# A change to a kernel

A Trainium2 kernel in raw Bass. Each change is traced through the code before it is run; then its result is given, and at the end why.

## The inputs

From the reference program:

~~~python
kernel_name = 'mk_hybrid_d2_jaxref_r8_9a4760'
~~~

The reference program's inputs, by name, type and shape:

~~~text
L0_attn_a_x: float32 [2, 512, 512]
L0_attn_a_Wq_d: float32 [512, 12]
L0_attn_a_bq_d: float32 [12]
L0_attn_a_W_qk: float32 [12, 128]
L0_attn_a_b_qk: float32 [128]
L0_attn_a_Wkv_d: float32 [512, 4]
L0_attn_a_bkv_d: float32 [4]
L0_attn_a_Wv_u: float32 [4, 512]
L0_attn_a_bv_u: float32 [512]
L0_attn_a_Wo: float32 [512, 512]
L0_attn_a_bo: float32 [512]
L0_attn_b_Wq: float32 [4096, 512]
L0_attn_b_Wkr: float32 [512, 512]
L0_attn_b_Wdk: float32 [512, 512]
L0_attn_b_Wupk: float32 [512, 512]
L0_attn_b_Wupv: float32 [1024, 512]
L0_attn_b_Wo: float32 [512, 4096]
L0_ffn_weight: float32 [512, 512]
L0_ffn_bias: float32 [512]
L0_ffn_lora_A: float32 [3, 16, 512]
L0_ffn_lora_B: float32 [3, 512, 16]
L0_ffn_lora_start_indices: int32 [4]
L1_attn_a_wq_a: float32 [192, 512]
L1_attn_a_q_norm_w: float32 [192]
L1_attn_a_wq_b: float32 [6144, 192]
L1_attn_a_wkv_a: float32 [128, 512]
L1_attn_a_kv_norm_w: float32 [64]
L1_attn_a_wkv_b: float32 [8192, 64]
L1_attn_a_wo: float32 [512, 4096]
L1_attn_b_qkv_w: float32 [512, 1536]
L1_attn_b_qkv_b: float32 [1536]
L1_attn_b_out_w: float32 [512, 512]
L1_attn_b_out_b: float32 [512]
L1_ffn_W_base: float32 [512, 512]
L1_ffn_b_base: float32 [512]
L1_ffn_W_router: float32 [8, 512]
L1_ffn_A: float32 [8, 16, 512]
L1_ffn_B: float32 [8, 512, 16]
~~~

## The kernel

This version passes the check below. Parts that the changes do not touch are left out, as marked.

~~~python
from contextlib import ExitStack
import numpy as np
import concourse.bass as bass
from concourse import mybir
F32 = mybir.dt.float32
F32R = mybir.dt.float32r
BF16 = mybir.dt.bfloat16
I32 = mybir.dt.int32
U16 = mybir.dt.uint16
U32 = mybir.dt.uint32
ALU = mybir.AluOpType
ACT = mybir.ActivationFunctionType
AX = mybir.AxisListType
P = 128
BATCH, SEQ, DIM = 2, 512, 512
# ... lines 16 to 18 left out
HEADS = 32
# ... lines 20 to 26 left out
class Names:
    def __init__(self, nc, ctx, prefix):
        self.nc, self.ctx, self.prefix, self.sems = nc, ctx, prefix, []
        ctx.callback(self.release)
    def sb(self, name, shape, dt=F32):
        return self.ctx.enter_context(self.nc.sbuf_tensor(f"{self.prefix}_{name}", shape, dt))
    def early(self, name, shape, dt=F32):
        with self.nc.sbuf_tensor(f"{self.prefix}_{name}", shape, dt) as buffer:
            return buffer
    def ps(self, name, shape, dt=F32):
        return self.ctx.enter_context(self.nc.psum_tensor(f"{self.prefix}_{name}", shape, dt))
# ... lines 38 to 43 left out
def load_block(nc, m, d):
    ADAPTERS, STARTS = 3, 4
    AR = 16 * ADAPTERS
    with ExitStack() as ctx:
        n = Names(nc, ctx, "load")
        starts_i = n.sb("starts_i", [AR, STARTS], I32)
        starts, adapter_of_row = n.sb("starts", [AR, STARTS]), n.sb("adapter_of_row", [AR, 1])
        begun, count = n.sb("begun", [AR, BATCH, STARTS]), n.sb("count", [AR, BATCH])
        clipped, chosen, used = [n.sb(k, [AR, BATCH]) for k in ("clipped", "chosen", "used")]
        loaded, s_starts, s_gate, s_eps = [n.sem(k) for k in ("loaded", "starts", "gate", "eps")]
        block = ctx.enter_context(nc.Block())
        @block.sync
        def _(sp):
            sp.dma_start(starts_i[:, :], d["lora_starts"].partition_broadcast(AR)).then_inc(s_starts, 16)
            sp.dma_start(adapter_of_row[:, :], d["adapter_of_row"]).then_inc(s_starts, 16)
            sp.dma_start(m.x[:, :, :], d["x"].rearrange("b (t p) c -> p (b t) c", p=P)).then_inc(loaded, 16)
            sp.dma_start(m.ident[:, :], d["ident"]).then_inc(loaded, 16)
            sp.dma_start(m.ident16[:, :].bitcast(U16), d["ident16"]).then_inc(loaded, 16)
            sp.dma_start(m.mask[:, :, :].bitcast(U16), d["mask"]).then_inc(loaded, 16)
            sp.wait_ge(loaded, 64)
# ... lines 64 to 83 left out
def layernorm_block(nc, m, prefix):
    with ExitStack() as ctx:
# ... lines 86 to 89 left out
        std = n.sb("std", [P, TILES])
        rstd = n.sb("rstd", [P, TILES])
        xn = n.sb("xn", [P, 2, DIM])
        turned = [n.ps(f"turned{i}", [P, KT, P]) for i in range(2)]
        s_stats, s_aggr, s_var, s_std, s_rstd = [n.sem(k) for k in ("stats", "aggr", "var", "std", "rstd")]
        s_xn, s_turned, s_hi, s_lo = [n.sem(k) for k in ("xn", "turned", "hi", "lo")]
        block = ctx.enter_context(nc.Block())
        @block.vector
        def _(dve):
            for t in range(TILES):
                dve.bn_stats(stats[:, t, :], m.x[:, t, :]).then_inc(s_stats, 1)
            for t in range(TILES):
                dve.wait_ge(s_stats, t + 1)
# ... lines 103 to 184 left out
def ffn0_chain(nc, m, d, prefix, project=None):
# ... lines 186 to 188 left out
    with ExitStack() as ctx:
# ... lines 190 to 214 left out
        banks = 1 if project else 2
        xT_hi, xT_lo = n.sb("xT_hi", [P, 2, KT, P], F32R), n.sb("xT_lo", [P, 2, KT, P], F32R)
        first, second = Norm(n, "first", banks), Norm(n, "second", banks)
        y = [n.ps(f"y{i}", [P, DIM]) for i in range(2)]
        s_load, s_ones, s_bias, s_blo, s_parts, s_y, s_x = [
            n.sem(k) for k in ("load", "ones", "bias", "bias_lo", "bias_parts", "y", "x")]
        block = ctx.enter_context(nc.Block())
        whole = lambda w: w.rearrange("p k o -> p (k o)")
        def delta_bank(c):
            return (delta, y[0], y[1])[c][:, :] if c < 3 else delta[:, :]
        @block.sync
        def _(sp):
            sp.dma_start(bias[:, :], d["ffn0_bias"].unsqueeze(0)).then_inc(s_load, 16)
# ... lines 228 to 241 left out
        def _(pool):
            pool.memset(ones[:, :], 1.0).then_inc(s_ones, 1)
# ... lines 244 to 259 left out
        def _(act):
            def bias_hi():
                act.wait_ge(s_ones, 1)
                act.activation(ones_r[:, :], ones[:, :], ACT.Copy).then_inc(s_ones, 1)
# ... lines 264 to 412 left out
        def _(pe):
# ... lines 414 to 444 left out
            def linear(t):
                b = t // QT
                if t % QT == 0:
                    if project:
                        pe.wait_ge(s_wlo, KT * (b + 1))
                    elif b == 0:
                        for loaded in m.s_merged:
                            pe.wait_ge(loaded, 16)
# ... lines 453 to 464 left out
                if t == 0:
                    pe.wait_ge(s_ones, 2)
# ... lines 467 to 497 left out
def ffn1_chain(nc, m, d, prefix, project=False):
# ... lines 499 to 505 left out
    with ExitStack() as ctx:
# ... lines 507 to 537 left out
        turned = n.ps("turned", [P, HALF, P])
        y = [n.ps(f"y{i}", [P, DIM]) for i in range(3)]
        s_whi, s_wlo, s_wahi, s_walo, s_wbhi, s_wblo = [n.sem(k) for k in ("whi", "wlo", "wahi", "walo", "wbhi", "wblo")]
        s_load, s_ones, s_bias, s_blo, s_parts = [n.sem(k) for k in ("load", "ones", "bias", "bias_lo", "bias_parts")]
        s_proj, s_routed, s_route, s_gap, s_ratio, s_weighted, s_turned, s_thi, s_tlo, s_y, s_x = [
            n.sem(k) for k in ("proj", "routed", "route", "gap", "ratio", "weighted", "turned", "thi", "tlo", "y", "x")]
        block = ctx.enter_context(nc.Block())
        half = lambda x, q: x[:, HALF * q:HALF * (q + 1)]
        final = lambda xnT, t: xnT[:, :, bass.ts(t, P)]
        @block.sync
        def _(sp):
            sp.dma_start(bias[:, :], d["ffn1_bias"].unsqueeze(0)).then_inc(s_load, 16)
            sp.dma_start(expert_no[:, :], d["expert_no"].partition_broadcast(P)).then_inc(s_load, 16)
# ... lines 551 to 563 left out
        def _(pool):
            pool.memset(ones[:, :], 1.0).then_inc(s_ones, 1)
# ... lines 566 to 568 left out
        def _(act):
# ... lines 570 to 578 left out
            def bias_hi():
                act.wait_ge(s_ones, 1)
                act.activation(ones_r[:, :], ones[:, :], ACT.Copy).then_inc(s_ones, 1)
# ... lines 582 to 818 left out
        def _(pe):
# ... lines 820 to 856 left out
            def base(t):
                if t >= 3:
                    pe.wait_ge(s_x, t - 2)
                for k in range(KT):
                    if t == 0:
                        pe.wait_ge(s_wlo, k + 1)
                    mm3(pe, y[t % 3][:, :], pair(xT_hi, xT_lo, slice(None), t, k), pair(w_hi, w_lo, slice(None), k),
# ... lines 864 to 872 left out
            def experts(t):
                if t == 0:
                    pe.wait_ge(s_wblo, 1)
                    pe.wait_ge(s_ones, 2)
# ... lines 877 to 879 left out
                mm3(pe, y[t % 3][:, :], pair(weightedT_hi, weightedT_lo, slice(None), t), (wb_hi[:, :], wb_lo[:, :]),
# ... lines 881 to 1065 left out
class TwoPassUnits(Units):
    def __init__(self, n, fills, together, vdim, probsT_odd):
# ... lines 1068 to 1077 left out
        self.s_scores, self.s_max, self.s_maxT, self.s_shifted, self.s_by_key, self.s_exp = [
            n.sem(k) for k in ("scores", "max", "maxT", "shifted", "by_key", "exp")]
        self.s_fill, self.s_lo, self.s_recip = [n.sem(k) for k in ("fill", "outlo", "recip")]
    def pe_start(self, pe):
        for s in (self.s_scores, self.s_maxT, self.s_by_key, self.s_fill):
# ... lines 1083 to 1099 left out
    def score_by_key(self, pe, i, b, u, keys, rows):
# ... lines 1101 to 1103 left out
        pe.matmul(self.by_key[u % 2][:, :], keys, self.shifted[rows, b, :, :].rearrange("p t q -> p (t q)"),
                  start=True, stop=True).then_inc(self.s_by_key, 1)
# ... lines 1106 to 1116 left out
    def exponential(self, act, i, b, u, fill):
        act.wait_ge(self.s_by_key, done(self.of(i, b, u)))
# ... lines 1119 to 1121 left out
def attn0a_block(nc, m, d, prefix):
    QLAT, KVLAT, HD = 12, 4, 16
    ROWS = 3 * KVLAT
    MAX_ROW, GROUP = ROWS, 32
    G, TURNS = 4, HEADS // 4
    STEPS = TURNS * BATCH
    N = BATCH * SEQ
    NG, NU = 8, QT * G
    fills = [("Q", 0)]
    for step in range(STEPS + 1):
        if step >= 1:
            fills.append(("M", step - 1))
        if step + 1 < STEPS:
# ... lines 1135 to 1137 left out
    fills.append(("T", STEPS - 1))
    FILL = {f: at + 1 for at, f in enumerate(fills)}
    with ExitStack() as ctx:
# ... lines 1141 to 1167 left out
        s_out_bias, s_biased = n.sem("out_bias"), n.sem("biased")
        s_load, s_ones, s_hi, s_lo, s_lat, s_latev, s_kmix, s_vps, s_v = [
            n.sem(k) for k in ("load", "ones", "hi", "lo", "lat", "latev", "kmix", "vps", "vready")]
        s_aux, s_qpart, s_q, s_shifted = [n.sem(k) for k in ("aux", "qpart", "q", "shifted")]
        s_by_query, s_max, s_by_key, s_exp = [n.sem(k) for k in ("by_query", "max", "by_key", "exp")]
        s_pv, s_osb, s_recip, s_out = [n.sem(k) for k in ("pv", "osb", "recip", "tokens")]
        block = ctx.enter_context(nc.Block())
        LOADS = 6
        aux_flat = aux[:, :, :].rearrange("p t q -> p (t q)")
        @block.sync
        def _(sp):
            for dst, name in ((down[:, :, :], "a0_down"), (down_bias[:, :], "a0_down_bias"), (wqk[:, :], "a0_wqk"),
                              (wv[32:32 + KVLAT, :], "a0_wv"), (row_kind[:, :], "a0_row_kind")):
                src = d[name].rearrange("(k p) o -> p k o", p=P) if name == "a0_down" else d[name]
                sp.dma_start(dst, src).then_inc(s_load, 16)
# ... lines 1183 to 1193 left out
        def _(pool):
            pool.memset(negmax[:, :, :, :], 0.0).then_inc(s_ones, 1)
            pool.memset(values[:, :, :, HD:2 * HD], 0.0).then_inc(s_ones, 1)
            pool.wait_ge(s_ones, 2)
            pool.memset(values[:, :, :, HD:HD + 1], 1.0).then_inc(s_ones, 1)
# ... lines 1199 to 1202 left out
        def _(act):
# ... lines 1204 to 1220 left out
            def exponential(step, u):
                kt, j = divmod(u, G)
                act.wait_ge(s_by_key, NU * step + u + 1)
# ... lines 1224 to 1233 left out
            for step in range(STEPS + 2):
                for g in range(NG):
                    if g == 0 and step >= 2:
                        exponential(step - 2, NU - 2)
                        exponential(step - 2, NU - 1)
                    if g >= 1 and 1 <= step <= STEPS:
# ... lines 1240 to 1243 left out
                    if g == 3 and step + 1 < STEPS:
                        signed_queries(step + 1)
        @block.vector
        def _(dve):
# ... lines 1248 to 1274 left out
            def shift(step):
                dve.wait_ge(s_aux, FILL["M", step])
                if step >= 2:
                    dve.wait_ge(s_by_key, NU * (step - 1))
# ... lines 1279 to 1290 left out
            dve.wait_ge(s_ones, 3)
            for step in range(STEPS + 2):
                for g in range(NG):
                    if step < STEPS:
                        maximum(step, g)
                    if g == 0 and 1 <= step <= STEPS:
                        shift(step - 1)
                    if g == 3 and step + 1 < STEPS:
# ... lines 1299 to 1302 left out
        def _(pe):
            pe.wait_ge(s_lo, 1)
            for g in range(4):
                if g >= 2:
                    pe.wait_ge(s_latev, g - 1)
                for k in range(KT):
                    last = mm3(pe, proj[g % 2], pair(down_hi, down_lo, slice(None), k, bass.ts(g // 2, P)),
                               pair(m.xnT_hi, m.xnT_lo, slice(None), k, bass.ts(g % 2, SEQ)),
# ... lines 1311 to 1314 left out
            for t in range(TILES):
                if t >= 2:
                    pe.wait_ge(s_v, t - 1)
                mm3(pe, proj[t % 2], pair(lat_hi, lat_lo, slice(32, 32 + KVLAT), bass.ts(t, P)),
                    pair(wv_hi, wv_lo, slice(32, 32 + KVLAT)), start=True, stop=True).then_inc(s_vps, 1)
# ... lines 1320 to 1324 left out
            def project_queries(step):
                turn, b = divmod(step, BATCH)
                aux_free(("Q", step))
                mm3(pe, aux_flat, pair(wqk_hi, wqk_lo, slice(None), bass.ts(turn, P)),
                    pair(lat_hi, lat_lo, slice(0, QLAT + 1), bass.ts(b, SEQ)), start=True, stop=True).then_inc(s_aux, 1)
# ... lines 1330 to 1335 left out
            def scores(step, g):
# ... lines 1337 to 1342 left out
                for e in range(2):
                    rows = slice(GROUP * (2 * a + e), GROUP * (2 * a + e + 1))
# ... lines 1345 to 1347 left out
            def scores_by_key(step, u):
                kt, j = divmod(u, G)
                b = step % BATCH
                if NU * step + u >= 2:
                    pe.wait_ge(s_exp, NU * step + u - 1)
                if u == 0:
                    pe.wait_ge(s_shifted, step + 1)
                rows = slice(GROUP * j, GROUP * (j + 1))
                pe.matmul(by_key[u % 2][:, :], keys[rows, bass.ts(b * QT + kt, P)], shifted[rows, step % 2, :],
                          start=True, stop=True).then_inc(s_by_key, 1)
            def times_v(step, kt):
                turn, b = divmod(step, BATCH)
                pe.wait_ge(s_exp, NU * step + G * (kt + 1))
# ... lines 1361 to 1377 left out
            pe.wait_ge(s_ones, 3)
            for step in range(STEPS + 2):
                for g in range(NG):
                    if step < STEPS:
                        scores(step, g)
                    if g == 0 and step >= 2:
                        scores_by_key(step - 2, NU - 2)
                        scores_by_key(step - 2, NU - 1)
                    if g >= 1 and 1 <= step <= STEPS:
                        scores_by_key(step - 1, 2 * g - 2)
                        scores_by_key(step - 1, 2 * g - 1)
                    if g == 0 and 1 <= step <= STEPS:
# ... lines 1390 to 1392 left out
                    if g in (4, 6) and 1 <= step <= STEPS:
                        times_v(step - 1, (g - 4) // 2)
                    if g == 2 and step + 1 < STEPS:
# ... lines 1396 to 1398 left out
def attn0b_block(nc, m, d, prefix):
    G, TURNS, HD, ROT = 4, 8, 128, 64
    filled = list(m.pre_count)
    PAIRS = 2
# ... lines 1403 to 1418 left out
        at, p = divmod(r, PAIRS)
        i, t = divmod(at, TILES)
        return at, i, t // QT, t % QT, p
    with ExitStack() as ctx:
# ... lines 1423 to 1426 left out
        with ExitStack() as first:
            take_sb = lambda name, shape, dt=F32: first.enter_context(nc.sbuf_tensor(f"{prefix}_{name}", shape, dt))
# ... lines 1429 to 1446 left out
        q_raw = n.sb("q_raw", [P, SEQ])
# ... lines 1448 to 1452 left out
        NB = len(proj)
# ... lines 1454 to 1459 left out
        s_kload = [n.sem("kload0"), n.sem("kload1")]
        s_vload = [n.sem("vload0"), n.sem("vload1")]
        s_wq, s_wo, s_wqhi, s_wqlo, s_wohi, s_wolo = [n.sem(k) for k in ("wq", "wo", "wqhi", "wqlo", "wohi", "wolo")]
        s_c, s_e, s_rope, s_qadd, s_qhi, s_qlo, s_x = [n.sem(k) for k in ("c", "e", "rope", "qadd", "qhi", "qlo", "x")]
        s_scores, s_max, s_exp, s_recip, s_scaled, s_turned, s_pv, s_ohi, s_olo = [
            n.sem(k) for k in ("scores", "max", "exp", "recip", "scaled", "turned", "pv", "ohi", "olo")]
        s_copied = [n.sem("copied_first"), n.sem("copied_second")]
        s_raw = n.sem("raw")
        block = ctx.enter_context(nc.Block())
        def query_bank(c):
            return proj[c] if c < NB else aux[:, :]
        ROT_BLOCKS = [f for f in kinds if f[0] in "RN"]
        PART = {f: at for at, f in enumerate(ROT_BLOCKS)}
        def weights_of(f):
            return 2 + 2 * (f[1] // 8) if f[0] == "V" else {"D": 0, "R": 1, "N": 3}[f[0]]
# ... lines 1475 to 1518 left out
        def _(pool):
# ... lines 1520 to 1550 left out
            def load_keys(i, b):
                if i >= 1:
                    pool.wait_ge(s_scores, PAIRS * (TILES * (i - 1) + QT * (b + 1)))
                for kT, keys in ((kT_hi, keys_hi), (kT_lo, keys_lo)):
                    pool.dma_start(kT[:, b, :], keys[i].rearrange("s h r t -> (s h r) t")[:, bass.ts(b, SEQ)]).then_inc(
                        s_kload[b], 16)
# ... lines 1557 to 1590 left out
        def _(act):
# ... lines 1592 to 1599 left out
            def latent_hi(x):
                mt, b = divmod(x, BATCH)
                act.wait_ge(s_proj, PROJ["D", x] + 1)
                act.activation(cT_hi[:, mt, bass.ts(b, SEQ)], proj[PROJ["D", x] % NB], ACT.Copy).then_inc(s_chi, 1)
            def key_hi(f):
# ... lines 1605 to 1608 left out
                else:
                    act.wait_ge(s_proj, PROJ[f] + 1)
                    full = proj[PROJ[f] % NB]
# ... lines 1612 to 1614 left out
            def value(x):
# ... lines 1616 to 1618 left out
                act.activation(v_out[:, x % 2, :], proj[PROJ["V", x] % NB], ACT.Copy).then_inc(s_v, 1)
# ... lines 1620 to 1674 left out
            def query_out(c):
# ... lines 1676 to 1678 left out
                act.activation(q_raw[:, :], query_bank(c), ACT.Copy).then_inc(s_raw, 1)
# ... lines 1680 to 1707 left out
        def _(dve):
# ... lines 1709 to 1713 left out
            def latent_lo(x):
                mt, b = divmod(x, BATCH)
                dve.wait_ge(s_chi, x + 1)
                dve.tensor_tensor(cT_lo[:, mt, bass.ts(b, SEQ)], proj[PROJ["D", x] % NB],
                                  cT_hi[:, mt, bass.ts(b, SEQ)].bitcast(F32), ALU.subtract).then_inc(s_clo, 1)
            def rotate_key(f):
                at = PART[f]
                x = proj[PROJ[f] % NB]
# ... lines 1722 to 1725 left out
                for into, of in ((slice(0, 64), slice(64, P)), (slice(64, P), slice(0, 64))):
                    dve.tensor_tensor(by_sin[into, at % 2, :], x[of], sin_k[of, :], ALU.mult).then_inc(s_krot, 1)
            def key_lo(f):
                at = PART[f]
                full = by_cos[:, at % 2, :] if f[0] == "R" else proj[PROJ[f] % NB]
# ... lines 1731 to 1757 left out
            def rotate(c):
# ... lines 1759 to 1761 left out
                x = q_raw[:, :]
                dve.tensor_tensor(q_cos[:, c % 2, :], x, cos_q[:, :], ALU.mult).then_inc(s_rope, 1)
                for into, of in ((slice(0, 64), slice(64, P)), (slice(64, P), slice(0, 64))):
# ... lines 1765 to 1822 left out
        def _(pe):
# ... lines 1824 to 1835 left out
            def project_keys_values(f):
                kind, x = f
                which = weights_of(f)
                bank_free(PROJ[f] - NB)
                if f == ("N", 0):
                    pe.wait_ge(s_clo, 8)
                weights = lambda k: pair(w_hi, w_lo, slice(None), which % 2, k, slice(None))
                for k in range(KT):
                    if x % 8 == 0:
                        pe.wait_ge(s_klo, KT * which + k + 1)
                    if kind == "V":
                        lhs = pair(cT_hi, cT_lo, slice(None), k, bass.ts(x % 8, P))
                        rhs = pair(w_hi, w_lo, slice(None), which % 2, k)
                    else:
                        mt, b = divmod(x, BATCH)
                        lhs = pair(w_hi, w_lo, slice(None), which % 2, k, bass.ts(mt, P))
                        rhs = pair(m.xnT_hi, m.xnT_lo, slice(None), k, bass.ts(b, SEQ)) if kind in "DR" else pair(
                            cT_hi, cT_lo, slice(None), k, bass.ts(b, SEQ))
                    last = mm3(pe, proj[PROJ[f] % NB], lhs, rhs, start=k == 0, stop=k == KT - 1)
# ... lines 1855 to 1857 left out
            def project_queries(c):
                i, b, j = head_of(c)
                pe.wait_ge(s_wqlo, G * i + j + 1)
                if c < NB:
                    bank_free(len(kinds) + c - NB)
                if c >= LEAD + 3:
                    pe.wait_ge(s_x, c - LEAD - 2)
                elif c > NB:
                    pe.wait_ge(s_raw, c)
                for k in range(KT):
                    last = mm3(pe, query_bank(c), pair(wq_hi, wq_lo, slice(None), k, j),
                               pair(m.xnT_hi, m.xnT_lo, slice(None), k, bass.ts(b, SEQ)), start=k == 0, stop=k == KT - 1)
                last.then_inc(s_c, 1)
            def project_output(at):
# ... lines 1872 to 1877 left out
                for j in range(G):
                    if at % TILES == 0:
                        pe.wait_ge(s_wolo, G * (at // TILES) + j + 1)
                    last = mm3(pe, aux[:, :], pair(oT_hi, oT_lo, slice(None), at % 2, j), pair(wo_hi, wo_lo, slice(None), j),
                               start=j == 0, stop=j == G - 1)
                last.then_inc(s_e, 1)
            def score(r):
                at, i, b, qt, p = place(r)
                width = (qt + 1) * P
                if qt == 0 and p == 0:
                    pe.wait_ge(s_kload[b], 32 * (i + 1))
# ... lines 1889 to 1891 left out
                keys = pair(kT_hi, kT_lo, slice(None), b, slice(0, width))
                for e in range(PAIRS):
                    queries = pair(qT_hi, qT_lo, slice(None), 2 * p + e, b, bass.ts(qt, P))
# ... lines 1895 to 1940 left out
def attn1a_block(nc, m, d, prefix):
    G, TURNS = 4, HEADS // 4
    QLORA, LAT, ROT, HD = 192, 64, 64, 128
# ... lines 1944 to 1947 left out
    PAIRS = 2
    PER = BATCH * PAIRS * QT
    ROUNDS = TURNS * PER
    GROUPS = TURNS * BATCH * PAIRS
# ... lines 1952 to 1954 left out
    early, late = {}, {}
    for i in range(TURNS):
        for t in range(TILES):
            early[PER * (i - 1) + 7 + 2 * t] = [("C", i, t)]
            early[PER * (i - 1) + 8 + 2 * t] = [("Q", i, t)]
# ... lines 1960 to 1965 left out
    order = [f for r in range(FIRST, LAST + 1) for f in early.get(r, []) + late.get(r, [])]
# ... lines 1967 to 1972 left out
    with ExitStack() as ctx:
        n = Names(nc, ctx, prefix)
        with ExitStack() as first:
            take_sb = lambda name, shape, dt=F32: first.enter_context(nc.sbuf_tensor(f"{prefix}_{name}", shape, dt))
# ... lines 1977 to 2006 left out
        s_tables, s_wahi, s_walo, s_a, s_acopy, s_sq, s_eps, s_rms, s_rrms, s_ln, s_krot, s_kadd, s_lat, s_lhi, \
            s_llo, s_zero = [n.sem(k) for k in ("tables", "wahi", "walo", "a", "acopy", "sq", "eps", "rms", "rrms",
                                                "ln", "krot", "kadd", "lat", "lhi", "llo", "zero")]
        s_inq, s_ino, s_rhi, s_rlo, s_whi, s_wlo, s_ghi, s_glo = [
            n.sem(k) for k in ("inq", "ino", "rhi", "rlo", "whi", "wlo", "ghi", "glo")]
        s_w, s_g, s_c, s_q, s_e, s_n = [n.sem(f"fill_{k}") for k in "wgcqen"]
        s_clat, s_rope, s_padd, s_qhi, s_qlo, s_x = [n.sem(k) for k in ("clat", "rope", "padd", "qhi", "qlo", "x")]
        s_scores, s_max, s_exp, s_turned, s_pv, s_recip, s_wide, s_row, s_on, s_ohi, s_olo = [
            n.sem(k) for k in ("scores", "max", "exp", "turned", "pv", "recip", "wide", "row", "on", "ohi", "olo")]
        s_copied = [n.sem("copied_first"), n.sem("copied_second")]
        block = ctx.enter_context(nc.Block())
        def half(y, heads, h):
            return y.rearrange("p (g h x) -> p g h x", g=heads, h=2)[:, :, h, :]
        def by_head(x):
            return x.rearrange("p (g x) -> p g x", g=G)
        def columns(h):
            return h % (BATCH * PAIRS)
# ... lines 2024 to 2055 left out
        def _(pool):
            pool.memset(rms_eps[:, :], RMS_EPS).then_inc(s_eps, 1)
            pool.memset(qT_hi[:, 0, 0:DIM].bitcast(F32), 0.0).then_inc(s_zero, 1)
            for at, w in enumerate((wq_hi, wq_lo)):
                pool.wait_ge(s_zero, at + 1)
                pool.tensor_copy(w[Q2:P, 1, :, :].rearrange("p g x -> p (g x)"),
                                 qT_hi[Q2:P, 0, 0:DIM].bitcast(F32)).then_inc(s_zero, 1)
            pool.wait_ge(s_zero, 3)
# ... lines 2064 to 2084 left out
            for r in range(FIRST, LAST + 2):
                for kind, i, t in early.get(r, []):
# ... lines 2087 to 2094 left out
        def _(act):
# ... lines 2096 to 2178 left out
            for r in range(FIRST, LAST + 2):
# ... lines 2180 to 2184 left out
                for kind, i, t in early.get(r, []):
# ... lines 2186 to 2202 left out
        def _(dve):
# ... lines 2204 to 2280 left out
                dve.tensor_tensor(wo_lo[:, k, :], aux[FILL["G", i, k] % 2][:, :], wo_hi[:, k, :].bitcast(F32),
                                  ALU.subtract).then_inc(s_glo, 1)
# ... lines 2283 to 2292 left out
            for r in range(FIRST, LAST + 1):
# ... lines 2294 to 2297 left out
                for kind, i, t in early.get(r, []):
# ... lines 2299 to 2316 left out
        def _(pe):
            def project_latents(t):
                if t >= 2:
                    pe.wait_ge(s_acopy, t - 1)
                for k in range(KT):
                    if t == 0:
                        pe.wait_ge(s_walo, k + 1)
                    last = mm3(pe, aux[t % 2][:, 0:NA], pair(m.xnT_hi, m.xnT_lo, slice(None), k, bass.ts(t, P)),
                               pair(wa_hi, wa_lo, slice(None), k), start=k == 0, stop=k == KT - 1)
# ... lines 2326 to 2341 left out
            pe.wait_ge(s_zero, 3)
# ... lines 2343 to 2374 left out
            def project_queries(i, t):
# ... lines 2376 to 2379 left out
                for k in range(2):
                    last = mm3(pe, aux[FILL["C", i, t] % 2][:, :], pair(latT_hi, latT_lo, slice(None), k, bass.ts(t, P)),
# ... lines 2382 to 2391 left out
            def project_output(i, t):
# ... lines 2393 to 2398 left out
                for pr in range(PAIRS):
                    last = mm3(pe, aux[FILL["E", i, t] % 2][:, :],
                               pair(oT_hi, oT_lo, slice(None), PAIRS * b + pr, bass.ts(qt, P)),
                               pair(wo_hi, wo_lo, slice(None), pr), start=pr == 0, stop=pr == PAIRS - 1)
# ... lines 2403 to 2409 left out
            def score(r):
# ... lines 2411 to 2416 left out
                keys = pair(latT_hi, latT_lo, slice(None), 2, bass.ds(b * SEQ, width))
                for e in range(PAIRS):
                    queries = pair(qT_hi, qT_lo, slice(None), 2 * pr + e, bass.ts(t, P))
# ... lines 2420 to 2451 left out
            for r in range(FIRST, LAST + 1):
                if 0 <= r < ROUNDS:
                    score(r)
                for kind, i, t in early.get(r, []):
# ... lines 2456 to 2475 left out
def attn1b_block(nc, m, d, prefix):
    G, TURNS, HD = 4, HEADS // 4, 16
    PAIRS, ROWS = 2, 64
    USED = 3 * HD
    STEPS = TURNS * BATCH
    KINDS = 2
    BLOCKS_OF_KIND = KT * BATCH
    NB = KINDS * BLOCKS_OF_KIND
    GROUPS = [(3, 0), (2, 0), (3, 1), (2, 1), (1, None), (0, None)]
    BY_KEY = [(0, (0,)), (0, (1,)), (0, (2,)), (0, (3,)), (1, (0,)), (1, (1,)), (1, (2,)), (1, (3,)),
              (2, (0, 2)), (2, (1, 3)), (3, (0, 2)), (3, (1, 3))]
    NG, NU = len(GROUPS), len(BY_KEY)
    EXP_OF_KT = [4, 8, 10, 12]
    fills = []
    for step in range(STEPS + 2):
        if 1 <= step <= STEPS:
# ... lines 2492 to 2497 left out
    with ExitStack() as ctx:
        n = Names(nc, ctx, prefix)
        spread = [nc.dram_tensor(f"{prefix}_{kind}_spread", (HEADS, 2 * HD, BATCH * SEQ), F32R, kind="Internal").ap()
                  for kind in "kq"]
        spread_raw = [x.bitcast(F32) for x in spread]
        with ExitStack() as first:
            take_sb = lambda name, shape, dt=F32: first.enter_context(nc.sbuf_tensor(f"{prefix}_{name}", shape, dt))
# ... lines 2505 to 2513 left out
        rope = m.pre[1][:, :].rearrange("p (a b t) -> p a b t", a=2, b=2)
        swap = n.sb("swap", [P, P])
        bias_col = n.sb("bias_col", [P, KINDS * KT])
        bias_v, out_bias = n.sb("bias_v", [P, DIM]), n.sb("out_bias", [P, DIM])
        ident408 = n.sb("ident408", [P, P], BF16)
        values = n.sb("values", [P, TILES, HEADS, 2 * HD])
        k_mix = n.sb("k_mix", [P, 3, PAIRS, SEQ], F32R)
        q_mix = n.sb("q_mix", [P, 3, PAIRS, SEQ], F32R)
        negmax = n.sb("negmax", [P, 2, QT, 2, ROWS])
        recip = n.sb("recip", [P, 2, QT, G])
        by_query = [n.ps(f"by_query{i}", [P, 2, SEQ]) for i in range(2)]
        by_key = [n.ps(f"by_key{i}", [P, SEQ]) for i in range(2)]
        aux, out = n.ps("aux", [P, QT, P]), n.ps("out", [P, QT, P])
        proj = [by_query[0][:, 0, :], by_query[1][:, 0, :]]
        s_out_bias, s_biased = n.sem("out_bias"), n.sem("biased")
        s_load, s_w, s_whi, s_wlo, s_zero, s_ones = [n.sem(k) for k in ("load", "w", "whi", "wlo", "zero", "ones")]
# ... lines 2530 to 2532 left out
        s_spread = [n.sem("spread_even"), n.sem("spread_odd")]
        s_kload = [n.sem(f"kload{i}") for i in range(3)]
        s_qload = [n.sem(f"qload{i}") for i in range(3)]
        s_aux, s_shifted = [n.sem(k) for k in ("aux", "shifted")]
        s_by_query, s_max, s_by_key, s_exp, s_causal = [
            n.sem(k) for k in ("by_query", "max", "by_key", "exp", "causal")]
        s_pv, s_osb, s_recip, s_out = [n.sem(k) for k in ("pv", "osb", "recip", "tokens")]
        block = ctx.enter_context(nc.Block())
        LOADED = 16 * 4
        aux_flat = aux[:, :, :].rearrange("p t q -> p (t q)")
        def columns(step):
            return bass.ts(step // BATCH, G * HD)
        def tiles(step):
            b = step % BATCH
            return slice(b * QT, (b + 1) * QT)
        @block.sync
        def _(sp):
# ... lines 2550 to 2557 left out
            def spread_out(i):
                kind, mt, b = blocks[i]
                into = spread_raw[kind][8 * mt:8 * mt + 8, :, bass.ts(b, SEQ)]
                sp.wait_ge(s_hi, i + 1)
                sp.dma_start(into[:, 0:HD, :], part_hi[:, i % 2, :].bitcast(F32)).then_inc(s_spread[i % 2], 16)
                sp.wait_ge(s_lo, i + 1)
                sp.dma_start(into[:, HD:2 * HD, :], part_lo[:, i % 2, :].bitcast(F32)).then_inc(s_spread[i % 2], 16)
            load_weights(1)
            sp.dma_start(out_bias[:, :], d["c1_bo"].partition_broadcast(P)).then_inc(s_out_bias, 16)
            for i in range(NB):
                spread_out(i)
                if i == 1:
                    load_weights(2)
                if i == BLOCKS_OF_KIND + 1:
                    sp.wait_ge(s_whi, 3 * KT)
                    sp.wait_ge(s_wlo, 3 * KT)
                    m.prefetch(sp, 0, w_in, d["c1_wo"].rearrange("(k p) o -> p k o", p=P))
            sp.wait_ge(s_cos, NB)
            sp.wait_ge(s_sin, NB)
            m.prefetch(sp, 1, m.pre[1][:, 0:KT * 136].rearrange("p (k o) -> p k o", k=KT),
                       d["ffn1_a"].rearrange("(k p) o -> p k o", p=P))
            m.prefetch(sp, 1, m.pre[1][:, KT * 136:KT * 136 + DIM], d["ffn1_b"])
        @block.gpsimd
        def _(pool):
            pool.memset(negmax[:, :, :, :, :], 0.0).then_inc(s_zero, 1)
            pool.memset(values[:, :, :, HD:2 * HD], 0.0).then_inc(s_zero, 1)
            pool.wait_ge(s_zero, 2)
            pool.memset(values[:, :, :, HD:HD + 1], 1.0).then_inc(s_zero, 1)
            for mix in (k_mix, q_mix):
                for i in range(3):
                    pool.tensor_copy(mix[:, i, :, :].rearrange("p a x -> p (a x)"),
                                     negmax[:, :, :, :, :].rearrange("p s t e x -> p (s t e x)")).then_inc(s_zero, 1)
            pool.wait_ge(s_zero, 9)
            for e in range(2):
                for i in range(3):
                    pool.dma_start(k_mix[ROWS * e + USED:ROWS * (e + 1), i, :, :], d["c1_ones"]).then_inc(s_ones, 16)
            def times_cos(i):
                kind, mt, b = blocks[i]
                pool.wait_ge(s_raw, i + 1)
                if i >= 2:
                    pool.wait_ge(s_turned, i - 1)
                pool.tensor_tensor(by_cos[:, i % 2, :], raw[:, i % 2, :], rope[:, kind, 0, :],
                                   ALU.mult).then_inc(s_cos, 1)
            def load(step):
                heads = slice(G * (step // BATCH), G * (step // BATCH) + G)
                if step >= 3:
                    pool.wait_ge(s_by_key, NU * (step - 2))
                for kind, mix, loaded in ((0, k_mix, s_kload), (1, q_mix, s_qload)):
                    src = spread[kind][heads, :, bass.ts(step % BATCH, SEQ)].rearrange("(a e) r t -> e r a t", e=2)
                    both, high = ((HD, 0), (0, 2 * HD))[kind]
                    for e in range(2):
                        at = ROWS * e
                        pool.dma_start(mix[at + both:at + both + 2 * HD, step % 3, :, :], src[e]).then_inc(
                            loaded[step % 3], 16)
                        pool.dma_start(mix[at + high:at + high + HD, step % 3, :, :], src[e, 0:HD]).then_inc(
                            loaded[step % 3], 16)
            pool.wait_ge(s_rope, 16)
            for i in range(NB):
                times_cos(i)
            pool.wait_ge(s_ones, 96)
            for written in s_spread:
                pool.wait_ge(written, 16 * 2 * (NB // 2))
            for step in range(3):
                load(step)
            zero = pool.to_reg(0.0)
            def keep_causal(step, kt):
                pool.wait_ge(s_exp, NU * step + EXP_OF_KT[kt])
                probs = probsT[step % 2][:, kt, :, kt, :]
                pool.affine_select(probs, probs, [[0, G], [1, P]], ALU.is_ge, zero, base=0,
                                   channel_multiplier=-1).then_inc(s_causal, 1)
            for step in range(STEPS):
                for kt in range(QT):
                    keep_causal(step, kt)
                if step + 3 < STEPS:
                    load(step + 3)
                if step == 2:
                    pool.wait_ge(s_out_bias, 16)
                if 2 <= step < 2 + TILES:
                    pool.tensor_tensor(m.x[:, step - 2, :], m.x[:, step - 2, :], out_bias[:, :], ALU.add).then_inc(s_biased, 1)
        @block.scalar
        def _(act):
# ... lines 2639 to 2655 left out
            def split(i):
                act.wait_ge(s_turned, i + 1)
                if i >= 2:
                    act.wait_ge(s_spread[i % 2], 16 * 2 * (i // 2))
                act.activation(part_hi[:, i % 2, :], turned_sb[:, i % 2, :], ACT.Copy).then_inc(s_hi, 1)
            def exponential(step, u):
                kt, js = BY_KEY[u]
                width = (QT - kt) * P
                act.wait_ge(s_by_key, NU * step + u + 1)
# ... lines 2665 to 2676 left out
            for i in range(NB + 1):
                if i < NB:
# ... lines 2679 to 2685 left out
            for step in range(STEPS + 2):
                for g in range(NG):
                    if g == 0 and step >= 2:
                        exponential(step - 2, NU - 2)
                        exponential(step - 2, NU - 1)
                    if g >= 1 and 1 <= step <= STEPS:
# ... lines 2692 to 2696 left out
        def _(dve):
# ... lines 2698 to 2715 left out
            def split(i):
                dve.wait_ge(s_hi, i + 1)
                if i >= 2:
                    dve.wait_ge(s_spread[i % 2], 16 * 2 * (i // 2))
                dve.tensor_tensor(part_lo[:, i % 2, :], turned_sb[:, i % 2, :], part_hi[:, i % 2, :].bitcast(F32),
                                  ALU.subtract).then_inc(s_lo, 1)
            def take_values(t):
                dve.wait_ge(s_proj, NB + t + 1)
# ... lines 2724 to 2739 left out
            def shift(step, p):
                dve.wait_ge(s_aux, FILL["M", step])
                if step >= 2:
                    dve.wait_ge(s_by_key, NU * (step - 1))
                dve.tensor_tensor(shifted[:, step % 2, p, :], aux_flat, q_mix[:, step % 3, p, :].bitcast(F32),
# ... lines 2745 to 2755 left out
            for i in range(NB):
# ... lines 2757 to 2765 left out
            for step in range(STEPS + 2):
                for g in range(NG):
                    if step < STEPS:
                        maximum(step, g)
                    if g == 0 and 1 <= step <= STEPS:
# ... lines 2771 to 2775 left out
        def _(pe):
            mask = m.mask[:, 1, :]
            def project(i):
# ... lines 2779 to 2781 left out
                for k in range(KT):
                    if i % BLOCKS_OF_KIND == 0:
                        pe.wait_ge(s_wlo, KT * kind + k + 1)
                    last = mm3(pe, proj[i % 2], pair(w_hi, w_lo, slice(None), kind, k, bass.ts(mt, P)),
                               pair(m.xnT_hi, m.xnT_lo, slice(None), k, bass.ts(b, SEQ)),
# ... lines 2787 to 2793 left out
            def project_values(t):
                if t < 2:
                    pe.wait_ge(s_raw, NB - 1 + t)
                else:
                    pe.wait_ge(s_v, t - 1)
                for k in range(KT):
                    if t == 0:
                        pe.wait_ge(s_wlo, KT * 2 + k + 1)
                    last = mm3(pe, proj[t % 2], pair(m.xnT_hi, m.xnT_lo, slice(None), k, bass.ts(t, P)),
                               pair(w_hi, w_lo, slice(None), 0, k), start=k == 0, stop=k == KT - 1)
# ... lines 2804 to 2820 left out
            def scores(step, g):
                qt, p = GROUPS[g]
                width = (qt + 1) * P
                if NG * step + g >= 2:
                    pe.wait_ge(s_max, NG * step + g - 1)
                if g == 0:
                    pe.wait_ge(s_kload[step % 3], LOADED * (step // 3 + 1))
                    pe.wait_ge(s_qload[step % 3], LOADED * (step // 3 + 1))
                for i, a in enumerate(range(PAIRS) if p is None else (p,)):
                    for e in range(2):
                        rows = slice(ROWS * e, ROWS * (e + 1))
                        pe.matmul(by_query[g % 2][:, e, i * width:(i + 1) * width],
                                  q_mix[rows, step % 3, a, bass.ts(qt, P)], k_mix[rows, step % 3, a, 0:width],
# ... lines 2834 to 2843 left out
            def scores_by_key(step, u):
                kt, js = BY_KEY[u]
                width = (QT - kt) * P
                if NU * step + u >= 2:
                    pe.wait_ge(s_exp, NU * step + u - 1)
                if u in (0, 2):
                    pe.wait_ge(s_shifted, PAIRS * step + u // 2 + 1)
                for i, j in enumerate(js):
                    a, e = divmod(j, 2)
                    rows = slice(ROWS * e, ROWS * (e + 1))
                    last = pe.matmul(by_key[u % 2][:, i * width:(i + 1) * width],
                                     k_mix[rows, step % 3, a, bass.ts(kt, P)], shifted[rows, step % 2, a, kt * P:SEQ],
                                     start=True, stop=True)
                last.then_inc(s_by_key, 1)
# ... lines 2858 to 2874 left out
            for i in range(NB + 1):
                if i < NB:
# ... lines 2877 to 2885 left out
            pe.wait_ge(s_sin, NB)
            pe.wait_ge(s_zero, 9)
            for step in range(STEPS + 2):
                for g in range(NG):
                    if step < STEPS:
                        scores(step, g)
                    if g == 0 and step >= 2:
                        scores_by_key(step - 2, NU - 2)
                        scores_by_key(step - 2, NU - 1)
                    if g >= 1 and 1 <= step <= STEPS:
                        scores_by_key(step - 1, 2 * g - 2)
                        scores_by_key(step - 1, 2 * g - 1)
                    if step < STEPS:
                        hide_later(step, g)
                    if g == 0 and 1 <= step <= STEPS:
# ... lines 2901 to 2905 left out
                    if g == 4 and 1 <= step <= STEPS:
                        times_v(step - 1, 0)
def lay_out_attention(o, a):
# ... lines 2909 to 2912 left out
    both = np.zeros((DIM, P), np.float32)
    both[:, 0:12], both[:, 32:36] = q, kv
    o["a0_down"] = np.concatenate([rows.reshape(DIM, P), both], 1)
# ... lines 2916 to 2921 left out
    spread = np.zeros((13, 8, 4, 8, 4), np.float32)
    spread[:, :, :, 0:3, :] = wqk
    o["a0_wqk"] = spread.reshape(13, 8 * P)
# ... lines 2925 to 2949 left out
class Model:
    def __init__(self, nc, ctx):
        self.x = ctx.enter_context(nc.sbuf_tensor("x_resident", [P, TILES, DIM], F32))
        with nc.sbuf_tensor("xnT", [P, 2, KT, TILES * P], F32R) as xnT:
            self.xnT_hi, self.xnT_lo = xnT[:, 0], xnT[:, 1]
        self.probsT_odd = ctx.enter_context(nc.sbuf_tensor("probsT_odd", [P, QT, 4, QT, P], F32))
        self.ident = ctx.enter_context(nc.sbuf_tensor("ident_f32", [P, P], F32))
        self.ident16 = ctx.enter_context(nc.sbuf_tensor("ident_bf16", [P, P], BF16))
        self.mask = ctx.enter_context(nc.sbuf_tensor("mask_bf16", [P, 2, P], BF16))
        self.eps = ctx.enter_context(nc.sbuf_tensor("eps", [P, 1], F32))
        self.gate = ctx.enter_context(nc.sbuf_tensor("gate", [48, BATCH], F32))
        self.pre, self.pre_r = [], []
        for i in range(2):
            with nc.sbuf_tensor(f"pre_r{i}", [P, KT * DIM], F32R) as rounded:
                self.pre_r.append(rounded)
            self.pre.append(ctx.enter_context(nc.sbuf_tensor(f"pre{i}", [P, KT * DIM], F32)))
# ... lines 2966 to 2976 left out
def build(nc, d):
    with ExitStack() as ctx:
# ... lines 2979 to 2981 left out
        with nc.sbuf_tensor("attn0a_tok", [P, TILES, DIM], F32) as m.tok:
# ... lines 2983 to 2988 left out
        with nc.sbuf_tensor("attn1b_tok", [P, TILES, DIM], F32) as m.tok:
            attn1b_block(nc, m, d, "attn1b")
            ffn1_chain(nc, m, d, "ffn1_after_b", project=True)
def shape_constants():
# ... lines 2993 to 2999 left out
    kind = np.arange(P) % 32 // 4
# ... lines 3001 to 3018 left out
    both, signed = np.concatenate([cos, cos], 1), np.concatenate([-sin, sin], 1)
    c["b1_cos_q"], c["b1_sin_q"] = tiles(both * scale), tiles(signed * scale)
    c["b1_cos_k"], c["b1_sin_k"] = tiles(both), tiles(signed)
# ... lines 3022 to 3061 left out
~~~

## The check

Each version is built for the chip and then run in the instruction-level simulator with its race detector on. The run must end, and the outputs must be finite and agree with the reference within bounds. A version can fail by a data race, a semaphore race, a deadlock, NaN or inf, wrong values, a read of memory that it has not written, or a refusal by the build. The simulator fills memory that was never written with NaN and refuses most reads of bytes that still belong to an earlier tile.

## Change 1, to the kernel above

~~~diff
--- before.py
+++ after.py
@@ -2517,7 +2517,9 @@
         bias_v, out_bias = n.sb("bias_v", [P, DIM]), n.sb("out_bias", [P, DIM])
         ident408 = n.sb("ident408", [P, P], BF16)
         values = n.sb("values", [P, TILES, HEADS, 2 * HD])
+        k_raw = n.early("k_raw", [P, 3, PAIRS, SEQ])
         k_mix = n.sb("k_mix", [P, 3, PAIRS, SEQ], F32R)
+        q_raw = n.early("q_raw", [P, 3, PAIRS, SEQ])
         q_mix = n.sb("q_mix", [P, 3, PAIRS, SEQ], F32R)
         negmax = n.sb("negmax", [P, 2, QT, 2, ROWS])
         recip = n.sb("recip", [P, 2, QT, G])
@@ -2562,6 +2564,19 @@
                 sp.dma_start(into[:, 0:HD, :], part_hi[:, i % 2, :].bitcast(F32)).then_inc(s_spread[i % 2], 16)
                 sp.wait_ge(s_lo, i + 1)
                 sp.dma_start(into[:, HD:2 * HD, :], part_lo[:, i % 2, :].bitcast(F32)).then_inc(s_spread[i % 2], 16)
+            def load(step):
+                heads = slice(G * (step // BATCH), G * (step // BATCH) + G)
+                if step >= 3:
+                    sp.wait_ge(s_by_key, NU * (step - 2))
+                for kind, mix, loaded in ((0, k_raw, s_kload), (1, q_raw, s_qload)):
+                    src = spread_raw[kind][heads, :, bass.ts(step % BATCH, SEQ)].rearrange("(a e) r t -> e r a t", e=2)
+                    both, high = ((HD, 0), (0, 2 * HD))[kind]
+                    for e in range(2):
+                        at = ROWS * e
+                        sp.dma_start(mix[at + both:at + both + 2 * HD, step % 3, :, :], src[e]).then_inc(
+                            loaded[step % 3], 16)
+                        sp.dma_start(mix[at + high:at + high + HD, step % 3, :, :], src[e, 0:HD]).then_inc(
+                            loaded[step % 3], 16)
             load_weights(1)
             sp.dma_start(out_bias[:, :], d["c1_bo"].partition_broadcast(P)).then_inc(s_out_bias, 16)
             for i in range(NB):
@@ -2577,6 +2592,11 @@
             m.prefetch(sp, 1, m.pre[1][:, 0:KT * 136].rearrange("p (k o) -> p k o", k=KT),
                        d["ffn1_a"].rearrange("(k p) o -> p k o", p=P))
             m.prefetch(sp, 1, m.pre[1][:, KT * 136:KT * 136 + DIM], d["ffn1_b"])
+            sp.wait_ge(s_zero, 9)
+            for written in s_spread:
+                sp.wait_ge(written, 16 * 2 * (NB // 2))
+            for step in range(STEPS):
+                load(step)
         @block.gpsimd
         def _(pool):
             pool.memset(negmax[:, :, :, :, :], 0.0).then_inc(s_zero, 1)
@@ -2598,27 +2618,9 @@
                     pool.wait_ge(s_turned, i - 1)
                 pool.tensor_tensor(by_cos[:, i % 2, :], raw[:, i % 2, :], rope[:, kind, 0, :],
                                    ALU.mult).then_inc(s_cos, 1)
-            def load(step):
-                heads = slice(G * (step // BATCH), G * (step // BATCH) + G)
-                if step >= 3:
-                    pool.wait_ge(s_by_key, NU * (step - 2))
-                for kind, mix, loaded in ((0, k_mix, s_kload), (1, q_mix, s_qload)):
-                    src = spread[kind][heads, :, bass.ts(step % BATCH, SEQ)].rearrange("(a e) r t -> e r a t", e=2)
-                    both, high = ((HD, 0), (0, 2 * HD))[kind]
-                    for e in range(2):
-                        at = ROWS * e
-                        pool.dma_start(mix[at + both:at + both + 2 * HD, step % 3, :, :], src[e]).then_inc(
-                            loaded[step % 3], 16)
-                        pool.dma_start(mix[at + high:at + high + HD, step % 3, :, :], src[e, 0:HD]).then_inc(
-                            loaded[step % 3], 16)
             pool.wait_ge(s_rope, 16)
             for i in range(NB):
                 times_cos(i)
-            pool.wait_ge(s_ones, 96)
-            for written in s_spread:
-                pool.wait_ge(written, 16 * 2 * (NB // 2))
-            for step in range(3):
-                load(step)
             zero = pool.to_reg(0.0)
             def keep_causal(step, kt):
                 pool.wait_ge(s_exp, NU * step + EXP_OF_KT[kt])
@@ -2628,8 +2630,6 @@
             for step in range(STEPS):
                 for kt in range(QT):
                     keep_causal(step, kt)
-                if step + 3 < STEPS:
-                    load(step + 3)
                 if step == 2:
                     pool.wait_ge(s_out_bias, 16)
                 if 2 <= step < 2 + TILES:
@@ -2824,6 +2824,7 @@
                 if NG * step + g >= 2:
                     pe.wait_ge(s_max, NG * step + g - 1)
                 if g == 0:
+                    pe.wait_ge(s_ones, 96)
                     pe.wait_ge(s_kload[step % 3], LOADED * (step // 3 + 1))
                     pe.wait_ge(s_qload[step % 3], LOADED * (step // 3 + 1))
                 for i, a in enumerate(range(PAIRS) if p is None else (p,)):
~~~

### Trace

1. The diff, hunk by hunk.
 - Allocation: `k_raw` and `q_raw`, F32 `[P, 3, PAIRS, SEQ]`, taken with `n.early` directly before `k_mix` and `q_mix`.
 - SP: a new `load(step)` writes `k_raw`/`q_raw` from `spread_raw`, incrementing `s_kload[step % 3]`/`s_qload[step % 3]`.
 - SP tail: waits `s_zero` 9 and both `s_spread`, then issues all STEPS loads.
 - Pool: `load` goes, with the waits on `s_ones` 96 and `s_spread`, the first three loads and `load(step + 3)`.
 - PE: `pe.wait_ge(s_ones, 96)` at g == 0 of `scores`.

2. Do the new names cover the matmul operands' bytes? `early` opens `nc.sbuf_tensor` in a `with` and returns after it closes, so the space is free again. The next line, `k_mix = n.sb("k_mix", [P, 3, PAIRS, SEQ], F32R)`, asks for 3·2·512·4 = 12288 bytes per partition, exactly what `k_raw` took. `q_raw` and `q_mix` pair the same way. `Model` builds `pre_r{i}` and `pre{i}` in this form, early name first. No allocation stands between the two members of either pair, so they share an address, and no net space is added.

3. Who writes before the first read, byte by byte? Pool copies zeros over all of `k_mix` and `q_mix`, three slots each: `s_zero` goes 1, 2, 3 by memsets, then 4..9 by six copies. For k, `both, high = (16, 0)`: rows 16..47 and 0..15 of each 64-row half. For q, (0, 32): rows 0..31 and 32..47. The c1_ones DMAs write k rows 48..63 (`ROWS * e + USED`). Rows 48..63 of q stay zero from the copies. Every row in use is written under one of the aliased names.

4. Can an SP load cross the zero copies? `sp.wait_ge(s_zero, 9)` comes before the first load, and 9 is the final value. It closes the write-after-write across engines.

5. Can a load cross the c1_ones DMAs, now that nothing waits for 96 ahead of it? The load touches rows 0..47 of each half and ones touches 48..63, so they are disjoint. The reader of ones is PE, in `k_mix[rows, ...]`. Six DMAs of 16 give 96, and PE now waits for that before the first matmul of each step. `shift` reads `q_mix`, not `k_mix`. The ones bytes therefore have an ordered reader.

6. DRAM: can SP read the spread tensors before they have landed? NB = 2·4·2 = 16, eight blocks per parity, two DMAs each: 16·2·8 = 256 per semaphore. SP waits for `16 * 2 * (NB // 2)` = 256 on both. The Trainium skill's DMA page says the same queue does not order a dependent DMA but the full completion count does; these waits are full counts.

7. Counts by hand. Each load gives four DMAs per kind, 64 = LOADED. Step 0 puts `s_kload[0]` at 64 and PE waits 64·1. Step 7 uses slot 1: loads 1, 4, 7 give 192, and 64·(7//3+1) = 192. Step 15 uses slot 0: loads 0,3,...,15 give 384 = 64·6. STEPS = 8·2 = 16, and `range(STEPS)` issues each once.

8. Does slot reuse race? `load(3)` waits for `s_by_key` 12, all key-side matmuls of step 0. Those follow PE's `scores(0, ...)` in order, and they need `s_shifted`, which DVE raises after its `q_mix` reads in both `shift(0, p)`. `load(7)` waits for 60, which is steps 0..4 complete, so slot 1 from step 4 is free. `load(15)` waits for 156, steps 0..12. PE had to see the old load's full count before those matmuls, so two loads on one slot are never in flight and their increments cannot mix in one wait.

9. Is there a cycle? SP blocks in `load(3)` until step 0's by-key matmuls finish. They need loads 0, 1 and 2 at most: the final two units of step 0 are issued on PE at step index 2, g == 0, after `scores(2, 0)`, which needs load 2, already issued. For `load(15)`, step 12's last units come after `scores(14, 0)`, which needs load 14, issued earlier. SP's earlier waits, `s_cos` 16 and `s_sin` 16, concern preparation only; PE itself waits for `s_sin` NB before scoring. The prefetches and out_bias are issued ahead of the loads, so `s_out_bias` still arrives. The body of `m.prefetch` is left out; its printed calls come before scoring in both versions.

10. Legality and values. The Trainium skill's DMA page allows casts only from GpSimd and says a float32r destination always casts. Here the source is `spread_raw`, an F32 view, and the destination F32 `k_raw`, so the SP queue makes a plain copy. Is a rounding lost? `part_hi` is written by ACT and `part_lo` by DVE, each read back through `.bitcast(F32)`, the form of F32R tiles; their declarations are left out. Rounding happened at those producers, so copied bits equal what the cast gave. Destination `mix[16:48, s, :, :]` is 32×2×512 against `src[e]` as r, a, t = 32, 2, 512; partitions are dim 0. `k_mix` as a name still has F32R writers, the Pool copies.

11. What else rested on Pool's removed waits? `times_cos` reads `raw` and writes `by_cos`; SP waits `s_cos` 16 before loading, so anything later laid over those buffers remains behind PE's scores. The spread DMAs' reads of `part_hi`/`part_lo` are covered likewise through SP's `s_spread` waits. `keep_causal` waits on `s_exp` by itself. The `m.x` add waits for `s_out_bias` and follows `keep_causal`; it touches neither mix. The layout inside `first` is left out, but the chain into PE is preserved.

12. Weighing: no fault found. The riskiest access is SP writing `k_mix` bytes under the name `k_raw` without rounding; adjacent equal-size allocations, `sp.wait_ge(s_zero, 9)` and the `s_kload` waits close it in memory and time. What remains is a builder check on float32r producers seen through an alias. The forecast is a pass.

Verdict before the run: it passes the check (chance of passing: 87 in 100).

### Result

The version read memory that it had not written, or went out of bounds.

~~~text
RuntimeError: Attempt to read data for sbuf tensor attn1b_q_mix (id: 238) accessed memory that's potentially conflicting with
  - attn1b_q_raw (line 34, 
~~~

## Trying a fix

The message refuses a read named `attn1b_q_mix` (id 238) because its bytes belong to `attn1b_q_raw`; the text is cut after "line 34", so the reader is not shown. `early` gives `q_raw` the 12288 bytes per partition that `q_mix` takes next. The zero copies write `q_mix`, then the new SP `load` writes `q_raw`, and the first reader of the slot is likely the matmul in `scores(0, 0)`. `shift` would meet the same refusal, and `k_raw` and `k_mix` have the same slip. To pass the simulator, these rows must be read under the name last written. Pool therefore reads the landed raw rows, 0..47 of each 64-row half, and rounds them into the mix name in place; PE waits for that.

~~~diff
--- before.py
+++ after.py
@@ -2536,4 +2536,5 @@
         s_kload = [n.sem(f"kload{i}") for i in range(3)]
         s_qload = [n.sem(f"qload{i}") for i in range(3)]
+        s_in_place = n.sem("in_place")
         s_aux, s_shifted = [n.sem(k) for k in ("aux", "shifted")]
         s_by_query, s_max, s_by_key, s_exp, s_causal = [
@@ -2619,7 +2620,16 @@
                 pool.tensor_tensor(by_cos[:, i % 2, :], raw[:, i % 2, :], rope[:, kind, 0, :],
                                    ALU.mult).then_inc(s_cos, 1)
+            def round_in_place(step):
+                for raw_mix, mix, loaded in ((k_raw, k_mix, s_kload), (q_raw, q_mix, s_qload)):
+                    pool.wait_ge(loaded[step % 3], LOADED * (step // 3 + 1))
+                    for e in range(2):
+                        rows = slice(ROWS * e, ROWS * e + USED)
+                        pool.tensor_copy(mix[rows, step % 3, :, :].rearrange("p a x -> p (a x)"),
+                                         raw_mix[rows, step % 3, :, :].rearrange("p a x -> p (a x)")).then_inc(s_in_place, 1)
             pool.wait_ge(s_rope, 16)
             for i in range(NB):
                 times_cos(i)
+            for step in range(3):
+                round_in_place(step)
             zero = pool.to_reg(0.0)
             def keep_causal(step, kt):
@@ -2631,4 +2641,6 @@
                 for kt in range(QT):
                     keep_causal(step, kt)
+                if step + 3 < STEPS:
+                    round_in_place(step + 3)
                 if step == 2:
                     pool.wait_ge(s_out_bias, 16)
@@ -2826,6 +2838,5 @@
                 if g == 0:
                     pe.wait_ge(s_ones, 96)
-                    pe.wait_ge(s_kload[step % 3], LOADED * (step // 3 + 1))
-                    pe.wait_ge(s_qload[step % 3], LOADED * (step // 3 + 1))
+                    pe.wait_ge(s_in_place, 4 * (step + 1))
                 for i, a in enumerate(range(PAIRS) if p is None else (p,)):
                     for e in range(2):
~~~

Rows 0..47 of each half are loaded whole under the raw names, read under them once, and handed to the mix names before any matmul or `shift`; rows 48..63 never change name. Four copies a step match PE's `4 * (step + 1)`. Pool's wait for load `step + 3` needs only step `step` finished, so no cycle appears. The risk is how finely the simulator tracks ownership by partition, and a left-out reader or build rule; a pass is likelier. Chance of passing: 77 in 100.

The patched version failed with a data race.

~~~text
RaceCondition: Serialization hazard (Pool instruction with Q7 core 0 reading SBUF partitions 64-79 then Pool instruction with Q7 core 4 reading SBUF partitions 64-79): the earlier instruction is Pool instruction #670 and engine Pool is only synchronized with Pool instructions through #666 when the current instruction issues; two Q7 cores both reading, or both writing, the same 16 SBUF partitions at the same time can corrupt data and hang the Pool engine (seen on trn2 hardware). Make the Pool engine wait for the earlier instruction's completion before it issues the current one.
Earlier instruction:
I-24618 :  PL TensorCopy out=[dt.float32r@attn1b_q_mix_set+198656:[[3072, 48], [1, 1024]]] in=[dt.float32@attn1b_q_raw_set+198656:[[3072, 48], [1, 1024]]]  update:S[attn1b_in_place]++1
Current instruction:
[cut]
~~~

### A second try, on top of the first

The read refusal is gone; the first patch fell short by adding Pool copies from partition 64 among Pool instructions from partition 0. Pool counts Q7 cores from the operand's start, so in the copy of rows 64..111 core 0 serves 64-79; in a full-width instruction core 4 does. The current instruction is cut, likely `keep_causal(0, 0)`. Its `s_exp` wait follows PE's wait for `s_in_place` 4, the copies of step 0, which fits "through #666"; #670 would then be the last copy of step 1. Pool never waits for its own copies. The reverse order is open too: `load(step + 3)` does not wait for `keep_causal(step, kt)` before the next copy from 64. Pool must wait both ways: for 4 copies a step, and for QT `s_causal` increments a step.

~~~diff
--- before.py
+++ after.py
@@ -2627,4 +2627,5 @@
                         pool.tensor_copy(mix[rows, step % 3, :, :].rearrange("p a x -> p (a x)"),
                                          raw_mix[rows, step % 3, :, :].rearrange("p a x -> p (a x)")).then_inc(s_in_place, 1)
+                pool.wait_ge(s_in_place, 4 * (step + 1))
             pool.wait_ge(s_rope, 16)
             for i in range(NB):
@@ -2642,4 +2643,5 @@
                     keep_causal(step, kt)
                 if step + 3 < STEPS:
+                    pool.wait_ge(s_causal, QT * (step + 1))
                     round_in_place(step + 3)
                 if step == 2:
~~~

Every return to start partition 0 now follows all copies. Every later group of copies follows QT selects a step, and so also the older `m.x` addition. `times_cos` is covered before step 0 through SP's `s_cos` wait. The halves of one group share no partitions. Both waits count work Pool has already issued, so neither can block. What remains is a numeric or left-out ordering fault that the early stop hid. Chance of passing: 85 in 100.

The patched version passed the check.

The run confirms that both faults are gone; it was not run on a chip. The patch cures them and keeps the DMAs on SP. Pool still waits for each load and rounds it. The second try misnamed the copies: in the message, 198656 = 64·3072 + 2·1024 is slot 2, so #670 is the last copy of step 2. If the current instruction is `keep_causal(0, 0)`, its `s_exp` wait also follows `scores(1, 0)`, which waits for `s_in_place` 8; #666 is then the last copy of step 1. "Every return to start partition 0 now follows all copies" is false: the first q copy follows the second k copy without a wait, harmlessly. No run tested the `s_causal` wait alone; its need is a guess where `times_v` is left out.

## Why change 1 failed

The deciding rule comes from the check: the simulator refuses most reads of bytes that still belong to another tensor. Before the change, the zero copies and the loads wrote `k_mix` and `q_mix`, the names that the readers use.

The second fault came with the first patch, under a rule of the Pool engine: two Q7 cores must not both read, or both write, the same 16 partitions at the same time, and the cores are counted from the operand's start partition. Before the patch, the printed Pool compute instructions of this block ran from partition 0, so each core kept its own partitions.

For the alias, only the checker objects, as far as the printed code shows: same address, equal 4-byte elements, and `s_qload` waited at its full count, which the Trainium skill's DMA page says means the data has landed. That `part_hi` and `part_lo` are already rounded rests on declarations left out. If they are, the added copies change no bits and, for the alias, only satisfy the checker. The hazard between two cores, by contrast, is real on trn2.

The trace in hindsight. Step 3 stopped short: "Every row in use is written under one of the aliased names." That sentence is true, but the step took a shared address to be enough, although the check names the owner of bytes as a separate condition. The printed code showed the mismatch: loads write `k_raw` and `q_raw`, while `scores`, `scores_by_key` and `shift` read the mix names.

Step 2 leaned on `pre_r{i}` and `pre{i}` as a precedent. Their allocation is printed, but it does not show through which name bytes are written and then read.

Step 12 repeated the error by letting "adjacent equal-size allocations" close the riskiest access, and it put the leftover risk in a builder check, whereas the simulator refused the read. The counts in steps 6 to 9 (256, 192, 384, 60, 156) hold on recount. The patched version keeps the aliased pairs and adds what the trace did not look for: a copy that reads the raw name and writes the mix name.

To carry over. When a change moves a load to an overlapping tensor of another name, check under which name the last write before each read is made. In this simulator a shared address and correct semaphores do not make bytes written as `q_raw` readable as `q_mix`. When a repair adds Pool instructions, compare their start partitions with those of their neighbours, and wait for the earlier instruction where two cores would both read, or both write, the same 16 partitions.
